# A change to a kernel

A Trainium2 kernel in raw Bass. Each change is traced through the code before it is run; then its result is given, and at the end why.

## The inputs

From the reference program:

~~~python
kernel_name = 'mk_gps_d1_gnn_r8_0906a6'
~~~

The reference program's inputs, by name, type and shape:

~~~text
x: float32 [12500, 256]
src: int32 [212500]
dst: int32 [212500]
L0_gnn_W1: float32 [256, 128]
L0_gnn_b1: float32 [128]
L0_gnn_W2: float32 [128, 256]
L0_gnn_b2: float32 [256]
L0_mix_W_qk: float32 [2, 256, 256]
L0_mix_b_qk: float32 [2, 256]
L0_mix_W_v: float32 [256, 256]
L0_mix_b_v: float32 [256]
L0_mix_gamma: float32 [256]
L0_mix_beta: float32 [256]
L0_ffn_attention_mask: float32 [8, 1, 1, 512]
L0_ffn_wr: float32 [256, 1]
L0_ffn_br: float32 [1]
L0_ffn_w1: float32 [256, 1024]
L0_ffn_b1: float32 [1024]
L0_ffn_w2: float32 [1024, 256]
L0_ffn_b2: float32 [256]
~~~

## The kernel

This version passes the check below. Parts that the changes do not touch are left out, as marked.

~~~python
import concourse.bass as bass
from concourse import mybir
from contextlib import ExitStack
import math
def gps_layer_kernel(nc, x, src, dst, W1, b1, W2, b2, W_qk, b_qk, W_v, b_v, gamma, beta, attention_mask, wr, br,
                     w1, fb1, w2, fb2, out):
    f32, bf16, i32, i16 = mybir.dt.float32, mybir.dt.bfloat16, mybir.dt.int32, mybir.dt.int16
    ALU, ACT, AX = mybir.AluOpType, mybir.ActivationFunctionType, mybir.AxisListType
    ds = bass.ds
    P = 128
    N, D = x.shape
    F = W1.shape[1]
    HID = w1.shape[1]
# ... lines 14 to 19 stand in the diff
    PAIR = 2 * HALF
    PAIRS = 4 * math.ceil(math.ceil(E / (PAIR * P)) / 4)
    SUB = 32
# ... lines 23 to 31 left out
    ROW = PAIR * P
# ... lines 33 to 36 left out
    GROUP = 14
    GROUPS = TILES // GROUP
    DEG_GROUPS = 4
    UNITS = PAIRS // UNIT // DEG_GROUPS
# ... lines 41 to 45 left out
    KSEL = max(1, int(0.5 * N)) - 1
# ... lines 47 to 53 left out
    with ctx:
        def sb(name, shape, dt=f32):
            return ctx.enter_context(nc.sbuf_tensor(name, shape, dt))
        def sem(name):
            return ctx.enter_context(nc.semaphore(name))
        table = [nc.dram_tensor(f"table{i}", [TILES * P, F], f32).ap() for i in range(2)]
        base_rows = nc.dram_tensor("base_rows", [TILES * P, D], f32).ap()
        xs = sb("xs", [P, TILES, D])
        acc = sb("acc", [P, TILES + 1, F])
# ... lines 63 to 67 left out
        ident = sb("ident", [P, P])
        rstd = sb("rstd", [P, TILES])
        nmr = sb("nmr", [P, TILES])
        dinv = sb("dinv", [P, TILES])
        wts = sb("wts", [P, TILES])
        ctl = sb("ctl", [1, PAIRS + 1, 4], i32)
        gW1 = folded[:, 0:KD * F].rearrange("p (k f) -> p k f", k=KD)
        Pmix, rest = folded[:, KD * F:KD * (F + D)].rearrange("p (k d) -> p k d", k=KD), KD * (F + D)
        gW2, crow, wrrow = (folded[:, rest + i * D:rest + (i + 1) * D] for i in range(3))
        from_base, below_base = (folded[:, rest + 3 * D + i * P:rest + 3 * D + (i + 1) * P] for i in range(2))
        b1row = sb("b1row", [P, F])
        fb2row = sb("fb2row", [P, D])
        fb1col = sb("fb1col", [P, KH])
        brcol = sb("brcol", [P, 1])
        wide = sb("wide", [1, 1], i32)
        epscol = sb("epscol", [P, 1])
        base_col = sb("base_col", [P, 2 * PAIRS])
        sm = sb("sm", [P, 64])
# ... lines 86 to 88 left out
        def carve(*dims, dt=f32, start=None):
            if start is not None:
                at[0] = start
            n = math.prod(dims)
            words = n if dt not in (bf16, i16) else n // 2
            v = arena[:, at[0]:at[0] + words]
            at[0] += words
            assert at[0] <= ARENA, at[0]
            if dt != f32:
                v = v.bitcast(dt)
            names = " ".join("abcd"[:len(dims)])
            sizes = {"abcd"[i]: dims[i] for i in range(len(dims))}
            return v if len(dims) == 1 else v.rearrange(f"p ({names}) -> p {names}", **sizes)
# ... lines 102 to 122 left out
        S_even = carve(2, HALF, P)
# ... lines 124 to 128 left out
        Wq = xn
# ... lines 130 to 140 left out
        bvrow = carve(D)
        assert at[0] <= ARENA - 2 * HALF * P
        def S_of(layer, par, h):
# ... lines 144 to 156 stand in the diff
        eq = carve(TILES)
        colsum = carve(TILES)
        BITS = 3
        CAND = (1 << BITS) - 1
        ROUNDS = [(b, min(BITS, 31 - b)) for b in range(0, 31, BITS)][::-1]
        part = carve(CAND)
        cand = carve(CAND)
# ... lines 164 to 166 left out
        before = carve(TILES)
# ... lines 168 to 191 left out
        rrow = accf[0:1, 4 * ROW:4 * ROW + 26 * PAIRS].rearrange("p (r n) -> p r n", r=13)
        low_row = rrow[:, 5, PAIRS:PAIRS + ALL_UNITS]
        low_of = carve(ALL_UNITS, start=ARENA - PAIRS)
        steps32 = carve(SUBS * TILES, start=ARENA - PAIRS - SUBS * TILES)
# ... lines 196 to 207 stand in the diff
        def h1_slot(n):
            return bank[XT_BUFS + n % H1_SLOTS][:, 0:F]
        s_tail_zero = sem("x_tail_zeroed")
        s_xtail = sem("x_tail_loaded")
# ... lines 212 to 248 left out
        s_gath = [[sem(f"gathered{h}_{k}") for k in range(HALF // 2)] for h in range(4)]
        s_S = [[sem(f"S_ready{i}_{h}") for h in range(2)] for i in range(2)]
        s_sum = [[sem(f"visit_summed{i}_{h}") for h in range(2)] for i in range(2)]
        s_fl = [[sem(f"visit_added{i}_{h}") for h in range(2)] for i in range(2)]
# ... lines 253 to 266 left out
        s_mET = sem("mix_exps_transposed")
        s_mEe = sem("mix_exps_evacuated")
        s_mG = sem("mix_sums_ready")
# ... lines 270 to 282 stand in the diff
        s_var = sem("ff_variance_ready")
        s_sd = sem("ff_deviation_ready")
        s_ln = sem("ff_ln_ready")
        s_lT = sem("ff_ln_transposed")
        s_lTe = sem("ff_lnT_evacuated")
        s_h = sem("ff_hidden_halves_ready")
        s_H = sem("ff_gelu_halves_ready")
        s_y = sem("ff_rows_ready")
        s_yb = sem("ff_rows_biased")
        s_base = sem("base_rows_ready")
        s_basew = sem("base_rows_written")
        s_wd = sem("weighted_rows_ready")
        s_part = sem("selection_partials")
        s_cnt = sem("selection_counts")
# ... lines 297 to 303 left out
        base_t = base_rows.rearrange("(t p) d -> p t d", p=P)
# ... lines 305 to 308 left out
        def bc(ap, shape):
            return ap.broadcast_to(shape)
        own_table = "the kernel's own control table holds no other"
        def within(eng, value, least, most):
            return eng.snap(nc.s_assert_within(value, least, most, skip_runtime_bounds_check_because=own_table))
        def control_words(engine_type, g, first, n):
            _, words = nc.values_load_multi_w_load_instructions(
# ... lines 316 to 318 left out
        def places(eng, word):
            return [(within(eng, (word >> (16 * h + 7)) & (P - 1), 0, TILES - 1),
                     within(eng, (word >> (16 * h)) & (P - 1), 0, P - 1)) for h in range(2)]
        def next_turns(eng, word):
            return [within(eng, (word >> (16 + 8 * h)) & (P - 1), 0, P - 1) for h in range(2)]
# ... lines 324 to 329 stand in the diff
            begin = eng.snap(begin)
            windows = [within(eng, (word >> (8 * h)) & 0xFF, 1, TILES) for h in range(2)]
            return [(begin, windows[0]), (eng.snap(begin + windows[0] + 1), windows[1])]
        @block.sync
        def _(sp):
# ... lines 335 to 343 left out
            def load_x(g):
                tiles = slice(g * GROUP, min((g + 1) * GROUP, TILES - 1))
                sp.dma_start(xs[:, tiles, :], x_tiles[:, tiles, :]).then_inc(s_x[g], 16)
# ... lines 347 to 351 left out
            sp.wait_ge(s_tail_zero, 1)
            sp.dma_start(xs[0:LAST, TILES - 1, :], x[(TILES - 1) * P:N, :]).then_inc(s_xtail, 16)
            sp.dma_start(gW2[:, :], W2).then_inc(s_small, 16)
            sp.dma_start(b1row[:, :], row(b1)).then_inc(s_small, 16)
            sp.dma_start(crow[:, :], row(b2)).then_inc(s_small, 16)
            sp.dma_start(wrrow[:, :], row(wr.rearrange("d o -> (d o)"))).then_inc(s_small, 16)
            sp.dma_start(fb2row[:, :], row(fb2)).then_inc(s_small, 16)
            sp.dma_start(brcol[:, :], row(br)).then_inc(s_small, 16)
# ... lines 360 to 365 left out
            for first, past in TABLE1_PARTS:
                sp.wait_ge(s_hAe, past)
                sp.dma_start(table_t[0][:, first:past, :], acc[:, first:past, :]).then_inc(s_tab1, 16)
            with sp.Fori(0, TILES) as t:
                sp.wait_ge(s_fin, t + 1)
                sp.dma_start(table_t[1][:, ds(t, 1), :], acc[:, ds(t, 1), :]).then_inc(s_tab2, 16)
            sp.wait_ge(s_mixed, 1)
# ... lines 373 to 389 stand in the diff
                if j in STORED_BY_ACT:
                    continue
# ... lines 392 to 406 left out
        def _(pool):
            pool.memset(dst_rows_i[0:PAIRS, EDGES_IN_LAST:ROW], PAD_NODE).then_inc(s_pad, 1)
            pool.memset(src_rows_i[0:PAIRS, EDGES_IN_LAST:ROW], 0).then_inc(s_pad, 1)
            pool.memset(xs[:, TILES - 1, :], 0.0).then_inc(s_tail_zero, 1)
            pool.memset(ident[:, :], 0.0).then_inc(s_issue, 1)
# ... lines 412 to 429 left out
            pool.tensor_scalar(q_by_lane, lanes32[:, 0:WIN * LANE], float(SUB), None, ALU.mult).then_inc(s_const, 1)
# ... lines 431 to 437 left out
            def gather_layer(layer):
                for gg in range(sets):
                    pool.wait_ge(s_idx, layer * sets + gg + 1)
                    for i in range(SETS):
                        for h in range(2):
                            pool.wait_ge(s_sum[layer][h], gg * SETS + i + 1)
# ... lines 444 to 455 left out
            pool.wait_ge(s_tab1, 16 * len(TABLE1_PARTS))
            gather_layer(0)
# ... lines 458 to 463 stand in the diff
            for e in range(2):
                for b in range(PAIR // 4):
# ... lines 466 to 469 left out
                    act.activation(to[:, :, 4 * b:4 * b + 4], view, ACT.Copy).then_inc(s_eTe, 1)
            def evacuate_x(n):
# ... lines 472 to 474 left out
                act.activation(xTA[:, n % XT_BUFS, :], bank[n % XT_BUFS][:, 0:D], ACT.Copy).then_inc(s_TAe, 1)
            def evacuate_h1(n):
# ... lines 477 to 481 left out
                act.activation(acc[:, n, :], h1_slot(n), ACT.Copy, scale=both[:, n:n + 1]).then_inc(s_hAe, 1)
            def deviations(g):
                act.wait_ge(s_mvA, g + 1)
                act.activation(rstd[:, g * GROUP:(g + 1) * GROUP], ssq, ACT.Sqrt, bias=epscol[:, 0:1],
                               scale=1.0 / D).then_inc(s_sdA, 1)
# ... lines 487 to 501 left out
            act.dma_start(Wk, W_qk[1].rearrange("(k p) e -> p k e", p=P)).then_inc(s_mz, 16)
            act.dma_start(Wv, W_v.rearrange("(k p) e -> p k e", p=P)).then_inc(s_mz, 16)
            act.dma_start(bvrow, row(b_v)).then_inc(s_mz, 16)
            def mix(t, n):
                act.wait_ge(s_mG, t + 1)
                for j in range(2):
                    tile = 2 * t + j if isinstance(t, int) else act.snap(t * 2 + j)
                    last = act.activation(xn[:, j, :], xs[:, ds(tile, 1), :].rearrange("p a d -> p (a d)"), ACT.Identity,
                                          bias=nmr[:, ds(tile, 1)], scale=rstd[:, ds(tile, 1)])
                last.then_inc(s_mxn, 1)
                act.wait_ge(s_mT, t + 1)
                act.activation(xT.rearrange("p k n -> p (k n)"), pT[:, :], ACT.Copy).then_inc(s_mTe, 1)
                act.wait_ge(s_mb, t + 1)
                act.activation(sm[:, 22:24], sm[:, 20:22], ACT.Exp)
                for k in range(KD):
                    last = act.activation(ET[:, k, 0:n], pK[:, 2 * k * P:2 * k * P + n], ACT.Exp, bias=sm[:, 24 + k:25 + k],
                                          accum_out=sm[:, 26 + k:27 + k])
                last.then_inc(s_mE, 1)
                act.wait_ge(s_mET, t + 1)
                act.activation(En.rearrange("p j k n -> p (j k n)"), pE[:, :], ACT.Copy).then_inc(s_mEe, 1)
            with act.Fori(0, TWOS - 1) as t:
# ... lines 523 to 529 stand in the diff
            act.wait_ge(s_m3, 2)
            act.activation(sm[:, 34:36], sm[:, 32:34], ACT.Sqrt, bias=epscol[:, 0:1]).then_inc(s_m2, 1)
# ... lines 532 to 559 stand in the diff
                    last = act.activation(xs[:, t, :], xs[:, t, :], ACT.Copy, scale=selw[:, t:t + 1])
                last.then_inc(s_wsel, 1)
# ... lines 562 to 565 left out
        def _(pe):
# ... lines 567 to 571 left out
            def transpose_edges(e):
                pe.wait_ge((s_rowsf, s_srcf)[e], 1)
                rows = (dst_rows, src_rows)[e]
# ... lines 575 to 729 left out
            pe.wait_ge(s_mz, 16 * 3)
            pe.sem_inc(s_mG, 1)
            def pair_of_layer_1(gg, par, mixing, last_pair=False):
# ... lines 733 to 735 left out
                _, extra = control_words(mybir.EngineType.PE, g, 1, 2)
# ... lines 737 to 750 left out
            for c in range(KD):
                for k in range(KD):
# ... lines 753 to 759 stand in the diff
                                               ident[:, :])
            last.then_inc(s_m1, 1)
# ... lines 762 to 780 left out
                    pair_of_layer_1(gg, par, False)
            for par in range(2):
# ... lines 783 to 828 stand in the diff
                g = gg * 2 + par
# ... lines 830 to 878 stand in the diff
            def link(ins):
                steps[0] += 1
                ins.then_inc(s_dve, 1)
                dve.wait_ge(s_dve, steps[0])
            dve.memset(epscol[:, :], EPS)
            dve.wait_ge(s_mean, 1)
            dve.tensor_tensor(gW1[:, :, :], gW1[:, :, :], bc(bank[4][:, 0:F].rearrange("p (a f) -> p a f", a=1), [P, KD, F]),
                              ALU.subtract).then_inc(s_w1c, 1)
# ... lines 887 to 896 left out
            def stats_of_tile(n):
                if n % GROUP == 0:
                    dve.wait_ge(s_x[n // GROUP], 16)
                if n == TILES - 1:
                    dve.wait_ge(s_xtail, 16)
                return dve.bn_stats(statsA[:, n % GROUP, :], xs[:, n, :])
            def sums_of_stats(last):
# ... lines 904 to 910 left out
                dve.sem_inc(s_mvA, 1)
            def scales_of_group(g):
# ... lines 913 to 916 left out
                dve.tensor_tensor(both[:, gs], rstd[:, gs], dinv[:, gs], ALU.mult).then_inc(s_both, 1)
# ... lines 918 to 922 left out
            m_r, done_r, one_r = rrow[:, 5, 0:PAIRS], rrow[:, 6, 0:PAIRS], rrow[:, 7, 0:PAIRS]
# ... lines 924 to 981 left out
            def control_table():
# ... lines 983 to 987 left out
                link(dve.memset(one_r, 1.0))
                link(dve.tensor_tensor(span_i, hi_r, lo_r, ALU.subtract))
# ... lines 990 to 995 stand in the diff
                link(dve.memset(flag_r, 0.0))
                link(dve.tensor_tensor(flag_r[:, 0:PAIRS + 1], rel_r[:, 1:PAIRS + 2], rel_r[:, 0:PAIRS + 1], ALU.subtract))
# ... lines 998 to 1116 left out
                def step(ins):
                    k[0] += 1
                    ins.then_inc(s_mch, 1)
                    dve.wait_ge(s_mch, t * 5 + k[0])
# ... lines 1121 to 1174 left out
            dve.wait_ge(s_mu, TWOS)
# ... lines 1176 to 1188 left out
            dve.sem_inc(s_m3, 1)
# ... lines 1190 to 1202 left out
            dve.tensor_tensor(crow[:, :], crow[:, :], pT[:, 0:D], ALU.add).then_inc(s_mixed, 1)
# ... lines 1204 to 1208 left out
            flags, = control_words(mybir.EngineType.DVE, PAIRS, 1, 1)
            tend, _ = stage(dve, flags, 0)
            dve.wait_ge(s_fl[0][1], PAIRS)
# ... lines 1212 to 1280 stand in the diff
                    dve.wait_ge(s_fl[1][1], g1)
                    build_main(1, 0, g1, 1, turns[1])
            def prepare_selection():
# ... lines 1284 to 1292 left out
            pair_of_layer_2(0)
            with dve.Fori(1, PAIRS - 1) as g:
                pair_of_layer_2(g)
# ... lines 1296 to 1316 stand in the diff
            link(dve.tensor_tensor(wts[:, TILES - 1:TILES], wts[:, TILES - 1:TILES], lower[:, LAST:LAST + 1], ALU.mult))
            link(dve.tensor_tensor(wts[:, TILES - 1:TILES], wts[:, TILES - 1:TILES], sm[:, 57:58], ALU.add))
# ... lines 1319 to 1325 stand in the diff
            link(dve.tensor_scalar(ws, wts[:, :], sm[:, 58:59], None, ALU.mult))
            link(dve.tensor_tensor(ws[:, TILES - 1:TILES], ws[:, TILES - 1:TILES], lower[:, LAST:LAST + 1], ALU.mult))
            link(dve.tensor_tensor(ws[:, TILES - 1:TILES], ws[:, TILES - 1:TILES], sm[:, 57:58], ALU.add))
            for i, (b, n) in enumerate(ROUNDS):
# ... lines 1330 to 1332 left out
                for c in range(m):
                    last = dve.tensor_scalar(reach[:, c, :], ws, cand[:, c:c + 1], 0.0, ALU.is_ge, ALU.add,
# ... lines 1335 to 1343 stand in the diff
            link(dve.tensor_scalar(key, key, sm[:, 58:59], None, ALU.mult))
            thr = key
            link(dve.tensor_scalar(gt, wts[:, :], thr, 0.0, ALU.is_gt, ALU.add, accum_out=sm[:, 51:52]))
            link(dve.memset(colsum, 0.0))
# ... lines 1348 to 1362 stand in the diff
                    last = dve.scalar_tensor_tensor(slots[i][:, j, :], xs[:, t, :], selw[:, t:t + 1],
                                                    slots[i][:, j, :], ALU.mult, ALU.add)
# ... lines 1365 to 1370 left out
            for i in range(STEPS):
                dve.wait_ge(s_tl[i], 16)
                first = selected_rows(i)
                if i == STEPS - 1:
                    first.then_inc(s_tf, 1)
# ... lines 1376 to 1380 left out
def kernel(**inputs):
# ... lines 1382 to 1386 left out
    arrays, args = {}, []
    for name in _INS:
        a = _np.ascontiguousarray(inputs[name])
        arrays[f"in_{name}_dram"] = a
        args.append(nc.dram_tensor(f"in_{name}_dram", a.shape, _mybir.dt.from_np(a.dtype), kind="ExternalInput").ap())
    for i, (shape, dtype) in enumerate(_OUTS):
        dt = _mybir.dt.from_np(_np.dtype(dtype))
        args.append(nc.dram_tensor(f"out_{i}_dram", shape, dt, kind="ExternalOutput").ap())
# ... lines 1395 to 1398 left out
~~~

## The check

Each version is built for the chip and then run in the instruction-level simulator with its race detector on. The run must end, and the outputs must be finite and agree with the reference within bounds. A version can fail by a data race, a semaphore race, a deadlock, NaN or inf, wrong values, a read of memory that it has not written, or a refusal by the build. The simulator fills memory that was never written with NaN and refuses most reads of bytes that still belong to an earlier tile. The race detector takes semaphore waits and drains, with what follows from them, as order. Queue order serves between TensorE's matmuls and transposes, except in the row-tile case below; on another engine it does not order a compute instruction's write after an earlier compute instruction's read, whatever the distance. It also counts as data races, when nothing orders them, two engines on one PSUM bank and 32-partition quadrant, reads included; two matmuls from different row tiles of one tiling mode into one bank and quadrant; and two Pool instructions in which different Q7 cores both read or both write the same 16 partitions, the cores being counted from each operand's start partition. A wait on an engine's compute instruction covers its earlier compute instructions. Most reads of SBUF or PSUM bytes last written under another tensor's name are refused, padding included.

## Change 1, to the kernel above

~~~diff
--- before.py
+++ after.py
@@ -14,6 +14,7 @@
     E = src.shape[0]
     TILES = math.ceil(N / P)
     TWOS = TILES // 2
+    LAST_TWO = TWOS - 1
     LAST = N - (TILES - 1) * P
     KD, KH = D // P, HID // P
     HALF = 8
@@ -144,13 +145,22 @@
             return (S_odd if layer == 0 and par == 1 else S_even)[:, h]
         fw1 = carve(KD, HID, start=after_S)
         fw2 = carve(KH, D)
-        xnD = gW1[:, :, :].rearrange("p k f -> p (k f)")
-        x1 = carve(D)
-        ln = carve(D)
-        base = carve(D)
-        aggs = carve(F)
-        H = carve(KH, P)
-        T3 = H[:, KH - 3:KH, :]
+        H_rows = carve(KH - 1, 2 * P)
+        aggT = H_rows[:, 0, :]
+        xsT = H_rows[:, 1:1 + KD, :]
+        ln = H_rows[:, 1 + KD:1 + 2 * KD, :]
+        lnT = H_rows[:, 1 + 2 * KD:1 + 3 * KD, :]
+        assert KH == 2 + 3 * KD and 2 * P == D
+        H_last_row = gW1[:, :, :].rearrange("p k f -> p (k f)")
+        aggs = [carve(F), b1row[:, :]]
+        xn_rows = xs[:, TILES - 2:TILES, :]
+        x_end = S_even.rearrange("p h c n -> p (h c n)")[:, 0:2 * D].rearrange("p (j d) -> p j d", j=2)
+        H_end_row = S_even.rearrange("p h c n -> p (h c n)")[:, 2 * D:2 * D + 2 * P]
+        assert 2 * D + 2 * P <= HALF * P
+        def H_of(h, two=None):
+            if h < KH - 1:
+                return H_rows[:, h, :]
+            return H_end_row if isinstance(two, int) and two == LAST_TWO else H_last_row
         ones_m = carve(P, start=0)
         lower = carve(P)
         gt = carve(TILES)
@@ -196,12 +206,15 @@
         stats = sb("stats", [P, 6])
         stats2 = sb("stats2", [P, 2, 6])
         mv = sb("mv", [P, 2])
+        mv2 = sb("mv2", [P, 2, 2])
         bank = [ctx.enter_context(nc.psum_tensor(f"bank{i}", [P, 512], f32)) for i in range(8)]
         def visit_sum(layer, par, h):
             return bank[(4, 6)[h] if layer == 0 and par == 1 else h][:, 0:F]
         pT, pK, pE, pG = bank[2], bank[3], bank[2], bank[5]
-        pY1, pY = bank[3], bank[4]
-        pH = [bank[5], bank[6]]
+        pY1, pY, pA = bank[3], [bank[4], bank[5]], bank[6]
+        pH = [bank[5], bank[6], bank[2], bank[3]]
+        pCount, pBefore, pOver = bank[0], bank[1], bank[6]
+        unused_product = bank[7][:, 2 * P:2 * P + D]
         pDeg = bank[7]
         both = wts
         ramp2 = bank[7][:, 0:2 * P]
@@ -270,13 +283,13 @@
         s_mu = sem("mix_sums_added")
         s_mch2 = sem("mix_sum_chain")
         s_mz = sem("mix_weights_loaded")
-        s_wq = sem("query_weights_loaded")
         s_m1, s_m2, s_m3 = sem("lambda_pe"), sem("lambda_evacuated"), sem("lambda_dve")
         s_mixed = sem("mixer_folded")
         s_fw = sem("ff_weights_loaded")
         s_aggs = sem("agg_scaled")
         s_dxn = sem("ff_xn_ready")
         s_dT = sem("ff_first_transposed")
+        s_routed = sem("ff_rows_routed")
         s_dTe = sem("ff_first_evacuated")
         s_y1 = sem("mixed_rows_ready")
         s_dch = sem("ff_vector_chain")
@@ -324,6 +337,11 @@
         def stage(eng, word, k):
             rel = eng.snap(word >> (8 * k))
             return within(eng, rel & 0x7F, 0, TILES - 1), eng.snap((rel >> 7) & 1)
+        def half_of_two(eng, word, k):
+            step, flag = stage(eng, word, k)
+            odd = eng.snap(step & 1)
+            two = within(eng, step >> 1, 0, TWOS - 1)
+            return two, within(eng, step - odd, 0, TILES - 2), eng.snap(flag & (1 - odd)), eng.snap(flag & odd)
         def extra_steps(eng, engine_type, g, word):
             begin = nc.values_load(ctl[0:1, ds(g, 1), 3:4].rearrange("p a c -> p (a c)"), engines=[engine_type],
                                    min_val=0, max_val=2 * (TILES + 1) * PAIRS)
@@ -373,17 +391,23 @@
             sp.dma_start(fw1, w1.rearrange("(k p) h -> p k h", p=P)).then_inc(s_fw, 16)
             sp.dma_start(fw2, w2.rearrange("(k p) d -> p k d", p=P)).then_inc(s_fw, 16)
             sp.sem_inc(s_basew, 16)
-            with sp.Fori(0, TILES) as t:
-                sp.wait_ge(s_base, t + 1)
-                sp.dma_start(base_t[:, ds(t, 1), :], base.rearrange("p (a d) -> p a d", a=1)).then_inc(s_basew, 16)
-            sp.wait_ge(s_basew, 16 * (TILES + 1))
+            with sp.Fori(0, LAST_TWO) as two:
+                sp.wait_ge(s_base, two + 1)
+                t = sp.snap(two * 2)
+                sp.dma_start(base_t[:, ds(t, 2), :], xs[:, ds(t, 2), :]).then_inc(s_basew, 16)
+            sp.wait_ge(s_tail_zero, 2)
+            sp.dma_start(x_end[:, 0, :], x[(TILES - 2) * P:(TILES - 1) * P, :]).then_inc(s_xtail, 16)
+            sp.dma_start(x_end[0:LAST, 1, :], x[(TILES - 1) * P:N, :]).then_inc(s_xtail, 16)
+            sp.wait_ge(s_base, TWOS)
+            sp.dma_start(base_t[:, TILES - 2:TILES, :], xs[:, TILES - 2:TILES, :]).then_inc(s_basew, 16)
+            sp.wait_ge(s_basew, 16 * (TWOS + 1))
             def load_base(i):
                 sp.dma_start(slots[i], base_t[:, i * HG:(i + 1) * HG, :]).then_inc(s_tl[i], 16)
             for i in range(acc_slots + 1):
                 load_base(i)
             sp.wait_ge(s_part, 1)
             load_base(acc_slots + 1)
-            sp.wait_ge(s_wd, TILES)
+            sp.wait_ge(s_wd, TWOS)
             for i in range(acc_slots + 2, SLOTS):
                 load_base(i)
             for j in range(STEPS):
@@ -458,6 +482,8 @@
             next_indices(0)
             pool.wait_ge(s_tab2, 16 * TILES)
             gather_layer(1)
+            pool.wait_ge(s_sum[1][0], PAIRS + 2)
+            pool.memset(x_end, 0.0).then_inc(s_tail_zero, 1)
         @block.scalar
         def _(act):
             act.dma_start(gW1[:, :, :], W1.rearrange("(k p) f -> p k f", p=P)).then_inc(s_w1, 16)
@@ -523,7 +549,7 @@
                 mix(t, 2 * P)
             mix(TWOS - 1, P + LAST)
             act.wait_ge(s_mG, TWOS + 1)
-            act.dma_start(Wq, W_qk[0].rearrange("(k p) e -> p k e", p=P)).then_inc(s_wq, 16)
+            act.dma_start(Wq, W_qk[0].rearrange("(k p) e -> p k e", p=P)).then_inc(s_mz, 16)
             for i, (dsts, srcs) in enumerate(((GT, pT), (WqT, pK))):
                 act.wait_ge(s_m1, i + 1)
                 act.activation(dsts.rearrange("p k d -> p (k d)"), srcs[:, :], ACT.Copy).then_inc(s_m2, 1)
@@ -532,28 +558,38 @@
             act.wait_ge(s_m1, 4)
             act.activation(Pmix[:, :, :].rearrange("p k d -> p (k d)"), pG[:, :], ACT.Copy).then_inc(s_m2, 1)
             act.wait_ge(s_mixed, 1)
-            def ff_xn(t):
-                act.activation(xnD, xs[:, ds(t, 1), :].rearrange("p a d -> p (a d)"), ACT.Identity,
-                               bias=nmr[:, ds(t, 1)], scale=rstd[:, ds(t, 1)]).then_inc(s_dxn, 1)
-            def ff_of_tile(t, following):
-                act.wait_ge(s_dT, t + 1)
-                act.activation(T3.rearrange("p k n -> p (k n)"), pT[:, 0:3 * P], ACT.Copy).then_inc(s_dTe, 1)
+            def ff_xn(t, rows):
+                for j in range(2):
+                    tile = t + j if isinstance(t, int) else act.snap(t + j)
+                    last = act.activation(xn_rows[:, j, :], rows(tile), ACT.Identity, bias=nmr[:, ds(tile, 1)],
+                                          scale=rstd[:, ds(tile, 1)])
+                last.then_inc(s_dxn, 1)
+            def x_of(tile):
+                return xs[:, ds(tile, 1), :].rearrange("p a d -> p (a d)")
+            def ff_of_two(two, following):
+                act.wait_ge(s_dT, two + 1)
+                act.activation(aggT, pA[:, 0:2 * P], ACT.Copy)
+                act.activation(xsT.rearrange("p k n -> p (k n)"), pT[:, :], ACT.Copy).then_inc(s_dTe, 1)
                 if following is not None:
-                    ff_xn(following)
-                act.wait_ge(s_var, t + 1)
-                act.activation(sm[:, 40:41], mv[:, 1:2], ACT.Sqrt, bias=epscol[:, 0:1]).then_inc(s_sd, 1)
-                act.wait_ge(s_lT, t + 1)
-                act.activation(T3[:, 0:KD, :].rearrange("p k n -> p (k n)"), pT[:, 0:D], ACT.Copy).then_inc(s_lTe, 1)
+                    ff_xn(following, x_of)
+                act.wait_ge(s_var, two + 1)
+                act.activation(sm[:, 40:42], mv2[:, :, 1], ACT.Sqrt, bias=epscol[:, 0:1]).then_inc(s_sd, 1)
+                act.wait_ge(s_lT, two + 1)
+                act.activation(lnT.rearrange("p k n -> p (k n)"), pT[:, :], ACT.Copy).then_inc(s_lTe, 1)
+                act.wait_ge(s_routed, two + 1)
                 for half in range(2):
-                    act.wait_ge(s_h, t * 2 + (half + 1))
+                    act.wait_ge(s_h, two * 2 + (half + 1))
                     for k in range(half * (KH // 2), (half + 1) * (KH // 2)):
-                        last = act.activation(H[:, k, :], pH[half][:, (k % 4) * P:(k % 4 + 1) * P],
+                        last = act.activation(H_of(k, two), pH[k // 2][:, (k % 2) * 2 * P:(k % 2 + 1) * 2 * P],
                                               ACT.Gelu_apprx_tanh, bias=fb1col[:, k:k + 1])
                     last.then_inc(s_H, 1)
-            ff_xn(0)
-            with act.Fori(0, TILES - 1) as t:
-                ff_of_tile(t, act.snap(t + 1))
-            ff_of_tile(TILES - 1, None)
+            ff_xn(0, x_of)
+            with act.Fori(0, LAST_TWO - 1) as two:
+                ff_of_two(two, act.snap(two * 2 + 2))
+            ff_of_two(LAST_TWO - 1, None)
+            act.wait_ge(s_xtail, 16 * 3)
+            ff_xn(TILES - 2, lambda tile: x_end[:, tile - (TILES - 2), :])
+            ff_of_two(LAST_TWO, None)
             act.wait_ge(s_sel, 1)
             for i in range(STEPS):
                 for t in range(i * HG + ON_DVE, (i + 1) * HG):
@@ -753,7 +789,7 @@
                     last = nc.tensor.transpose(pT[:, k * D + c * P:k * D + (c + 1) * P], Gs[:, c, k * P:(k + 1) * P],
                                                ident[:, :])
             last.then_inc(s_m1, 1)
-            pe.wait_ge(s_wq, 16)
+            pe.wait_ge(s_mz, 16 * 4)
             for c in range(KD):
                 for k in range(KD):
                     last = nc.tensor.transpose(pK[:, c * D + k * P:c * D + (k + 1) * P], Wq[:, k, c * P:(c + 1) * P],
@@ -783,46 +819,54 @@
                 pair_of_layer_1(PAIRS // 2 - 1, par, False, last_pair=(par == 1))
             pe.wait_ge(s_mixed, 1)
             pe.wait_ge(s_fw, 32)
-            def ff_1(t):
-                pe.wait_ge(s_dxn, t + 1)
-                pe.wait_ge(s_aggs, t + 1)
-                nc.tensor.transpose(pT[:, 0:P], aggs, ident[:, :])
-                for k in range(KD):
-                    last = nc.tensor.transpose(pT[:, (k + 1) * P:(k + 2) * P], xnD[:, k * P:(k + 1) * P], ident[:, :])
+            def ff_1(two):
+                pe.wait_ge(s_dxn, two + 1)
+                pe.wait_ge(s_aggs, two + 1)
+                for j in range(2):
+                    nc.tensor.transpose(pA[:, j * P:(j + 1) * P], aggs[j], ident[:, :])
+                    for k in range(KD):
+                        last = nc.tensor.transpose(pT[:, (2 * k + j) * P:(2 * k + j + 1) * P],
+                                                   xn_rows[:, j, k * P:(k + 1) * P], ident[:, :])
                 last.then_inc(s_dT, 1)
-            def ff_mixed(t):
-                pe.wait_ge(s_dTe, t + 1)
-                nc.tensor.matmul(pY1[:, 0:D], T3[:, 0, :], gW2[:, :], start=True, stop=False)
-                for k in range(KD):
-                    last = nc.tensor.matmul(pY1[:, 0:D], T3[:, k + 1, :], Pmix[:, k, :], start=False,
-                                            stop=(k == KD - 1))
+            def ff_mixed(two):
+                pe.wait_ge(s_dTe, two + 1)
+                for j in range(2):
+                    nc.tensor.matmul(pY1[:, j * D:(j + 1) * D], aggT[:, j * P:(j + 1) * P], gW2[:, :], start=True, stop=False)
+                    for k in range(KD):
+                        last = nc.tensor.matmul(pY1[:, j * D:(j + 1) * D], xsT[:, k, j * P:(j + 1) * P], Pmix[:, k, :],
+                                                start=False, stop=(k == KD - 1))
                 last.then_inc(s_y1, 1)
-            def ff_2(t):
-                pe.wait_ge(s_ln, t + 1)
-                for k in range(KD):
-                    last = nc.tensor.transpose(pT[:, k * P:(k + 1) * P], ln[:, k * P:(k + 1) * P], ident[:, :])
+            def ff_2(two):
+                pe.wait_ge(s_ln, two + 1)
+                for j in range(2):
+                    for k in range(KD):
+                        last = nc.tensor.transpose(pT[:, (2 * k + j) * P:(2 * k + j + 1) * P],
+                                                   ln[:, j, k * P:(k + 1) * P], ident[:, :])
                 last.then_inc(s_lT, 1)
-            def ff_hidden_of(t, first, past):
+            def ff_hidden_of(two, first, past):
                 if first == 0:
-                    pe.wait_ge(s_lTe, t + 1)
+                    pe.wait_ge(s_lTe, two + 1)
+                    pe.wait_ge(s_yb, two + 1)
                 for h in range(first, past):
                     for k in range(KD):
-                        last = nc.tensor.matmul(pH[h // 4][:, (h % 4) * P:(h % 4 + 1) * P],
-                                                fw1[:, k, h * P:(h + 1) * P], T3[:, k, :],
+                        last = nc.tensor.matmul(pH[h // 2][:, (h % 2) * 2 * P:(h % 2 + 1) * 2 * P],
+                                                fw1[:, k, h * P:(h + 1) * P], lnT[:, k, :],
                                                 start=(k == 0), stop=(k == KD - 1))
                     if h % (KH // 2) == KH // 2 - 1:
                         last.then_inc(s_h, 1)
-            def ff_hidden(t, half):
-                ff_hidden_of(t, half * (KH // 2), (half + 1) * (KH // 2))
-            def ff_3_of(t, first, past):
-                pe.wait_ge(s_H, t * 2 + (first // (KH // 2) + 1))
-                for h in range(first, past):
-                    last = nc.tensor.matmul(pY[:, 0:D], H[:, h, :], fw2[:, h, :], start=(h == 0), stop=(h == KH - 1))
+            def ff_hidden(two, half):
+                ff_hidden_of(two, half * (KH // 2), (half + 1) * (KH // 2))
+            def ff_3_of(two, first, past):
+                pe.wait_ge(s_H, two * 2 + (first // (KH // 2) + 1))
+                for j in range(2):
+                    for h in range(first, past):
+                        last = nc.tensor.matmul(pY[j][:, 0:D], H_of(h, two)[:, j * P:(j + 1) * P], fw2[:, h, :],
+                                                start=(h == 0), stop=(h == KH - 1))
                 if past == KH:
                     last.then_inc(s_y, 1)
-            def ff_3(t, half):
-                ff_3_of(t, half * (KH // 2), (half + 1) * (KH // 2))
-            def of_tile(flag, stage_of, *args):
+            def ff_3(two, half):
+                ff_3_of(two, half * (KH // 2), (half + 1) * (KH // 2))
+            def when(flag, stage_of, *args):
                 with pe.If(flag > 0):
                     stage_of(*args)
             def pair_of_layer_2(gg, par, last_pair=False):
@@ -830,49 +874,55 @@
                 gg1 = held(gg * 32 + (32 + 32 * (PAIRS // 2)))
                 g1 = held(g + 1)
                 flags, extra = control_words(mybir.EngineType.PE, g, 1, 2)
-                (t0, f0), (t1, f1) = (stage(pe, flags, k) for k in range(2))
+                (two0, _, begins, ends), (two1, _, _, ended) = (half_of_two(pe, flags, k) for k in range(2))
                 extra_visits(1, gg1, g, par, extra, last_pair)
                 visit(1, gg1, g1, 2 * par,
-                      {1: lambda: of_tile(f1, ff_3, t1, 0), 4: lambda: of_tile(f1, ff_3, t1, 1),
-                       6: lambda: of_tile(f0, ff_1, t0)}, last_pair)
+                      {1: lambda: when(ended, ff_hidden, two1, 0),
+                       3: lambda: (when(ended, ff_hidden, two1, 1), when(ends, ff_mixed, two0))}, last_pair)
                 visit(1, gg1, g1, 2 * par + 1,
-                      {0: lambda: of_tile(f0, ff_mixed, t0), 4: lambda: of_tile(f0, ff_2, t0),
-                       6: lambda: of_tile(f0, ff_hidden, t0, 0)}, last_pair)
-                of_tile(f0, ff_hidden, t0, 1)
+                      {1: lambda: when(ended, ff_3, two1, 0), 2: lambda: when(ends, ff_2, two0),
+                       3: lambda: (when(ended, ff_3, two1, 1), when(begins, ff_1, two0))}, last_pair)
             with pe.Fori(0, PAIRS // 2 - 1) as gg:
                 for par in range(2):
                     pair_of_layer_2(gg, par)
             for par in range(2):
                 pair_of_layer_2(PAIRS // 2 - 1, par, last_pair=(par == 1))
             flags, = control_words(mybir.EngineType.PE, PAIRS, 1, 1)
-            (tend, _), (t1, f1) = (stage(pe, flags, k) for k in range(2))
-            with pe.If(f1 > 0):
-                ff_3(t1, 0)
-                ff_3(t1, 1)
-            with pe.If(tend + 1 < TILES):
-                with pe.Fori(tend, TILES - 1) as t:
-                    ff_1(t)
-                    ff_mixed(t)
-                    ff_2(t)
-                    ff_hidden(t, 0)
-                    ff_hidden(t, 1)
-                    ff_3(t, 0)
-                    ff_3(t, 1)
-            ff_1(TILES - 1)
-            ff_mixed(TILES - 1)
-            ff_2(TILES - 1)
-            ff_hidden(TILES - 1, 0)
+            tend, _ = stage(pe, flags, 0)
+            two1, _, _, ended = half_of_two(pe, flags, 1)
+            with pe.If(ended > 0):
+                for half in range(2):
+                    ff_hidden(two1, half)
+                for half in range(2):
+                    ff_3(two1, half)
+            with pe.If(tend + 2 < TILES):
+                with pe.Fori(tend, TILES - 2) as step:
+                    two = pe.snap(step >> 1)
+                    odd = pe.snap(step & 1)
+                    with pe.If(odd > 0):
+                        ff_mixed(two)
+                        ff_2(two)
+                        for half in range(2):
+                            ff_hidden(two, half)
+                        for half in range(2):
+                            ff_3(two, half)
+                    with pe.Else():
+                        ff_1(two)
+            ff_1(LAST_TWO)
+            ff_mixed(LAST_TWO)
+            ff_2(LAST_TWO)
+            ff_hidden(LAST_TWO, 0)
             for i in range(1 + len(ROUNDS)):
                 pe.wait_ge(s_part, i + 1)
-                nc.tensor.matmul(bank[2][:, 0:CAND], ones_m, part, start=True, stop=True).then_inc(s_cnt, 1)
+                nc.tensor.matmul(pCount[:, 0:CAND], ones_m, part, start=True, stop=True).then_inc(s_cnt, 1)
                 if i < 2:
-                    ff_hidden_of(TILES - 1, KH // 2 + 2 * i, KH // 2 + 2 * i + 2)
+                    ff_hidden_of(LAST_TWO, KH // 2 + 2 * i, KH // 2 + 2 * i + 2)
                 elif i - 2 < KH // 2:
-                    ff_3_of(TILES - 1, 2 * (i - 2), 2 * (i - 2) + 2)
+                    ff_3_of(LAST_TWO, 2 * (i - 2), 2 * (i - 2) + 2)
             pe.wait_ge(s_part, 2 + len(ROUNDS))
-            nc.tensor.matmul(bank[2][:, 0:TILES], ones_m, eq, start=True, stop=True)
-            nc.tensor.matmul(bank[3][:, 0:TILES], lower, eq, start=True, stop=True)
-            nc.tensor.matmul(bank[4][:, 0:1], ones_m, sm[:, 51:52], start=True, stop=True).then_inc(s_cnt, 1)
+            nc.tensor.matmul(pCount[:, 0:TILES], ones_m, eq, start=True, stop=True)
+            nc.tensor.matmul(pBefore[:, 0:TILES], lower, eq, start=True, stop=True)
+            nc.tensor.matmul(pOver[:, 0:1], ones_m, sm[:, 51:52], start=True, stop=True).then_inc(s_cnt, 1)
         @block.vector
         def _(dve):
             steps = [0]
@@ -990,6 +1040,10 @@
                 link(dve.tensor_scalar(span_i, span_i, 7, None, ALU.arith_shift_right))
                 link(dve.tensor_scalar(cnt_r, span_i, 1.0, None, ALU.add))
                 link(dve.tensor_tensor_scan(done_r[:, ::-1], m_r[:, ::-1], m_r[:, ::-1], 1e9, ALU.min, ALU.min))
+                even_i = rrow[:, 4, 0:PAIRS].bitcast(i32)
+                link(dve.tensor_copy(even_i, done_r))
+                link(dve.tensor_scalar(even_i, even_i, P - 2, None, ALU.bitwise_and))
+                link(dve.tensor_copy(done_r, even_i))
                 link(dve.memset(rel_r, 0.0))
                 link(dve.memset(ctl[:, :, :], 0))
                 link(dve.tensor_tensor_scan(rel_r[:, 2:PAIRS + 2], one_r, done_r, 0.0, ALU.add, ALU.min))
@@ -1212,69 +1266,78 @@
             builds_of_pair(1, 0)
             with dve.Fori(tend, TILES) as t:
                 finish_layer_1(t)
+            dve.sem_inc(s_yb, 1)
             dve.wait_ge(s_tab2, 16 * TILES)
-            class Chain:
-                PER = 7
-                def __init__(self, k=0):
-                    self.k = k
-                def step(self, t, ins):
-                    self.k += 1
-                    assert self.k <= Chain.PER
+            def ff_1(t):
+                for j in range(2):
+                    tile = t + j if isinstance(t, int) else dve.snap(t + j)
+                    last = dve.tensor_scalar(aggs[j], acc[:, ds(tile, 1), :].rearrange("p a f -> p (a f)"),
+                                             dinv[:, ds(tile, 1)], None, ALU.mult)
+                last.then_inc(s_aggs, 1)
+            NORM_STEPS = 7
+            def ff_norm(two, t, rows=None):
+                rows = xs[:, ds(t, 2), :] if rows is None else rows
+                k = [0]
+                def step(ins):
+                    k[0] += 1
                     ins.then_inc(s_dch, 1)
-                    dve.wait_ge(s_dch, t * Chain.PER + self.k)
-            def ff_1(t, ch):
-                ch.step(t, dve.tensor_scalar(aggs, acc[:, ds(t, 1), :].rearrange("p a f -> p (a f)"), dinv[:, ds(t, 1)],
-                                             None, ALU.mult))
-                dve.sem_inc(s_aggs, 1)
-                ch.step(t, dve.tensor_tensor(x1, xs[:, ds(t, 1), :].rearrange("p a f -> p (a f)"), crow[:, :],
-                                             ALU.add))
+                    dve.wait_ge(s_dch, two * NORM_STEPS + k[0])
+                tiles = [t, t + 1] if isinstance(t, int) else [t, dve.snap(t + 1)]
+                each = [xs[:, ds(tile, 1), :].rearrange("p a d -> p (a d)") for tile in tiles]
+                dve.wait_ge(s_y1, two + 1)
+                step(dve.tensor_tensor(xs[:, ds(t, 2), :], rows, bc(crow.rearrange("p (a d) -> p a d", a=1), [P, 2, D]),
+                                       ALU.add))
+                step(dve.tensor_tensor(xs[:, ds(t, 2), :], xs[:, ds(t, 2), :],
+                                       pY1[:, :].rearrange("p (a d) -> p a d", a=2), ALU.add))
                 dve.sem_inc(s_passed, 1)
-            def ff_norm(t, ch):
-                dve.wait_ge(s_y1, t + 1)
-                ch.step(t, dve.tensor_tensor(x1, x1, pY1[:, 0:D], ALU.add))
-                ch.step(t, dve.bn_stats(stats[:, :], x1))
+                for j in range(2):
+                    last = dve.bn_stats(stats2[:, j, :], each[j])
+                step(last)
                 dve.sem_inc(s_passed, 1)
-                dve.bn_aggr(mv[:, :], stats[:, :]).then_inc(s_var, 1)
-                dve.wait_ge(s_sd, t + 1)
-                ch.step(t, dve.reciprocal(sm[:, 41:42], sm[:, 40:41]))
-                dve.tensor_scalar(ln, x1, mv[:, 0:1], sm[:, 41:42], ALU.subtract, ALU.mult).then_inc(s_ln, 1)
-            def ff_route(t, ch):
-                dve.wait_ge(s_ln, t + 1)
-                dve.wait_ge(s_basew, t * 16 + 16)
-                dve.tensor_tensor(base, x1, ln, ALU.add).then_inc(s_base, 1)
-                dve.wait_ge(s_base, t + 1)
-                ch.step(t, dve.tensor_tensor_reduce(out=x1, in0=ln, in1=wrrow[:, :], scale=1.0, scalar=0.0,
-                                                    op0=ALU.mult, op1=ALU.add, accum_out=sm[:, 42:43]))
-                ch.step(t, dve.tensor_tensor(sm[:, 43:44], sm[:, 42:43], brcol[:, :], ALU.add))
-                dve.tensor_copy(wts[:, ds(t, 1)], sm[:, 43:44])
-                assert ch.k == Chain.PER
-            def ff_3(t):
-                rows = xs[:, ds(t, 1), :].rearrange("p a f -> p (a f)")
-                dve.wait_ge(s_y, t + 1)
-                dve.tensor_tensor(rows, pY[:, 0:D], fb2row[:, :], ALU.add).then_inc(s_yb, 1)
-                dve.wait_ge(s_yb, t + 1)
-                dve.tensor_scalar(rows, rows, sm[:, 43:44], None, ALU.mult).then_inc(s_wd, 1)
-            def ff_route_and_3(t):
-                ff_route(t, Chain(Chain.PER - 2))
-                ff_3(t)
+                for j in range(2):
+                    last = dve.bn_aggr(mv2[:, j, :], stats2[:, j, :])
+                last.then_inc(s_var, 1)
+                dve.wait_ge(s_sd, two + 1)
+                step(dve.reciprocal(sm[:, 42:44], sm[:, 40:42]))
+                for j in range(2):
+                    last = dve.tensor_scalar(ln[:, j, :], each[j], mv2[:, j, 0:1], sm[:, 42 + j:43 + j], ALU.subtract, ALU.mult)
+                last.then_inc(s_ln, 1)
+                dve.wait_ge(s_ln, two + 1)
+                dve.tensor_tensor(xs[:, ds(t, 2), :], xs[:, ds(t, 2), :], ln, ALU.add).then_inc(s_base, 1)
+                for j in range(2):
+                    step(dve.tensor_tensor_reduce(out=unused_product, in0=ln[:, j, :], in1=wrrow[:, :], scale=1.0, scalar=0.0,
+                                                  op0=ALU.mult, op1=ALU.add, accum_out=sm[:, 44 + j:45 + j]))
+                dve.sem_inc(s_routed, 1)
+                assert k[0] == NORM_STEPS - 1
+                dve.tensor_tensor(wts[:, ds(t, 2)], sm[:, 44:46], bc(brcol[:, 0:1], [P, 2]), ALU.add).then_inc(s_dch, 1)
+            def ff_3(two, t):
+                dve.wait_ge(s_y, two + 1)
+                dve.wait_ge(s_basew, two * 16 + 32)
+                dve.wait_ge(s_dch, two * NORM_STEPS + NORM_STEPS)
+                tiles = [t, t + 1] if isinstance(t, int) else [t, dve.snap(t + 1)]
+                each = [xs[:, ds(tile, 1), :].rearrange("p a f -> p (a f)") for tile in tiles]
+                for rows, product in zip(each, pY):
+                    last = dve.tensor_tensor(rows, product[:, 0:D], fb2row[:, :], ALU.add)
+                last.then_inc(s_yb, 1)
+                dve.wait_ge(s_yb, two + 2)
+                for tile, rows in zip(tiles, each):
+                    last = dve.tensor_scalar(rows, rows, wts[:, ds(tile, 1)], None, ALU.mult)
+                last.then_inc(s_wd, 1)
             def pair_of_layer_2(g, last=False):
                 g1, g3 = (g + 1, g + 3) if isinstance(g, int) else (dve.snap(g + 1), dve.snap(g + 3))
                 now, flags, extra = control_words(mybir.EngineType.DVE, g, 0, 3)
                 at_places, turns = places(dve, now), next_turns(dve, flags)
-                (t0, f0), (t1, f1) = (stage(dve, flags, k) for k in range(2))
-                ch = Chain()
+                (two0, t0, begins, ends), (two1, t1, _, ended) = (half_of_two(dve, flags, k) for k in range(2))
                 extra_visits(1, 0, g, at_places, extra)
-                with dve.If(f1 > 0):
-                    ff_route(t1, Chain(Chain.PER - 2))
-                with dve.If(f0 > 0):
-                    ff_1(t0, ch)
+                with dve.If(begins > 0):
+                    ff_1(t0)
+                with dve.If(ends > 0):
+                    ff_norm(two0, t0)
                 add_main(1, 0, 0, at_places[0], g3)
                 if not last:
                     build_main(1, 0, g1, 0, turns[0])
-                with dve.If(f1 > 0):
-                    ff_3(t1)
-                with dve.If(f0 > 0):
-                    ff_norm(t0, ch)
+                with dve.If(ended > 0):
+                    ff_3(two1, t1)
                 dve.wait_ge(s_fl[1][0], g1)
                 add_main(1, 0, 1, at_places[1], g3)
                 if not last:
@@ -1296,21 +1359,22 @@
             prepare_selection()
             pair_of_layer_2(PAIRS - 1, last=True)
             flags, = control_words(mybir.EngineType.DVE, PAIRS, 1, 1)
-            (tend, _), (t1, f1) = (stage(dve, flags, k) for k in range(2))
+            tend, _ = stage(dve, flags, 0)
+            two1, t1, _, ended = half_of_two(dve, flags, 1)
             dve.wait_ge(s_fl[1][1], PAIRS)
-            with dve.If(f1 > 0):
-                ff_route_and_3(t1)
-            def leftover(t, before):
-                ch = Chain()
-                ff_1(t, ch)
-                if before is not None:
-                    ff_3(before)
-                ff_norm(t, ch)
-                ff_route(t, ch)
-            leftover(tend, None)
-            with dve.If(tend + 1 < TILES):
-                with dve.Fori(tend + 1, TILES) as t:
-                    leftover(t, t - 1)
+            with dve.If(ended > 0):
+                ff_3(two1, t1)
+            with dve.If(tend + 2 < TILES):
+                with dve.Fori(tend, TILES - 2) as step:
+                    odd = dve.snap(step & 1)
+                    two, t = dve.snap(step >> 1), within(dve, step - odd, 0, TILES - 2)
+                    with dve.If(odd > 0):
+                        ff_norm(two, t)
+                        ff_3(two, t)
+                    with dve.Else():
+                        ff_1(t)
+            ff_1(TILES - 2)
+            ff_norm(LAST_TWO, TILES - 2, x_end)
             key, add_bits, rb = (sm[:, c:c + 1] for c in (52, 53, 54))
             key_i, add_i, cand_i = key.bitcast(i32), add_bits.bitcast(i32), cand.bitcast(i32)
             link(dve.memset(key_i, 0))
@@ -1319,7 +1383,7 @@
             link(dve.tensor_scalar(eq, wts[:, :], 0.0, 0.0, ALU.is_ge, ALU.add, accum_out=part[:, 0:1]))
             dve.sem_inc(s_part, 1)
             dve.wait_ge(s_cnt, 1)
-            link(dve.tensor_scalar(sm[:, 55:56], bank[2][:, 0:1], float(KSEL), None, ALU.is_ge))
+            link(dve.tensor_scalar(sm[:, 55:56], pCount[:, 0:1], float(KSEL), None, ALU.is_ge))
             link(dve.tensor_scalar(sm[:, 58:59], sm[:, 55:56], 2.0, -1.0, ALU.mult, ALU.add))
             link(dve.tensor_scalar(sm[:, 56:57], sm[:, 55:56], float(KSEL - (N - KSEL + 1)), float(N - KSEL + 1),
                                    ALU.mult, ALU.add))
@@ -1335,9 +1399,9 @@
                                              accum_out=part[:, c:c + 1])
                 last.then_inc(s_part, 1)
                 if i == KH // 2 + 3:
-                    ff_3(TILES - 1)
+                    ff_3(LAST_TWO, TILES - 2)
                 dve.wait_ge(s_cnt, i + 2)
-                link(dve.tensor_scalar(cand[:, 0:m], bank[2][:, 0:m], sm[:, 56:57], 0.0, ALU.is_ge, ALU.add,
+                link(dve.tensor_scalar(cand[:, 0:m], pCount[:, 0:m], sm[:, 56:57], 0.0, ALU.is_ge, ALU.add,
                                        accum_out=rb))
                 link(dve.tensor_scalar(add_i, rb, float(1 << b), None, ALU.mult))
                 link(dve.tensor_tensor(key_i, key_i, add_i, ALU.bitwise_or))
@@ -1348,15 +1412,15 @@
             link(dve.tensor_scalar(eq, wts[:, :], thr, None, ALU.is_equal))
             dve.sem_inc(s_part, 1)
             dve.wait_ge(s_cnt, 2 + len(ROUNDS))
-            link(dve.tensor_copy(colsum, bank[2][:, 0:TILES]))
+            link(dve.tensor_copy(colsum, pCount[:, 0:TILES]))
             link(dve.tensor_tensor_scan(before, colsum, zer, 0.0, ALU.add, ALU.add))
             link(dve.tensor_tensor(before, before, colsum, ALU.subtract))
-            link(dve.tensor_tensor(before, before, bank[3][:, 0:TILES], ALU.add))
-            link(dve.tensor_scalar(sm[:, 59:60], bank[4][:, 0:1], -1.0, float(KSEL), ALU.mult, ALU.add))
+            link(dve.tensor_tensor(before, before, pBefore[:, 0:TILES], ALU.add))
+            link(dve.tensor_scalar(sm[:, 59:60], pOver[:, 0:1], -1.0, float(KSEL), ALU.mult, ALU.add))
             link(dve.scalar_tensor_tensor(selw, before, sm[:, 59:60], eq, ALU.is_lt, ALU.mult))
             link(dve.tensor_tensor(selw, selw, gt, ALU.add))
             dve.sem_inc(s_sel, 1)
-            dve.wait_ge(s_wd, TILES)
+            dve.wait_ge(s_wd, TWOS)
             def selected_rows(i):
                 for j in range(ON_DVE):
                     t = i * HG + j
~~~

### Trace

1. The hunks, in order.
- `LAST_TWO`: a new Python constant.
- Arena: `x1, ln, base, aggs, H` become `H_rows` with `aggT`, `xsT`, `ln`, `lnT` inside it. `H_last_row` is gW1, `aggs[1]` is b1row, `xn_rows` is the last two tiles of xs, and `x_end` and `H_end_row` lie in S_even.
- Banks: pY=[4,5], pA=6, pH=[5,6,2,3], pCount=0, pBefore=1, pOver=6, `unused_product` in bank 7 columns 256:512. `mv2` is new.
- Semaphores: `s_wq` goes into `s_mz`; `s_routed` is new.
- `half_of_two`: registers for the two, its tile and its begin/end flags.
- SP: base stores of two tiles out of xs, and two reloads of x into `x_end`.
- Pool: a wait on `s_sum[1][0]` and a memset of `x_end`.
- ACT, PE, DVE: the feed-forward over 256 rows, in steps `begins`, `ends`, `ended`.
- Control table: `done_r` is rounded down to even. Selection: counts in the new banks.

2. Space. The asserts give KH=8, D=256, KD=2; the transpose of aggs gives F=128. Old words: 256·3+128+1024=1920. New: 7·256+128=1920. No growth. gW1 is KD·F=256 words, exactly 2P.

3. Schedule. `done_r` is masked with 126. The old tail ran tile TILES-1 unconditionally, so rel was at most TILES-1. `mix(TWOS - 1, P + LAST)` fits an even TILES, so the new maximum is TILES-2. Step 2k needs done at least 2k+2, so both tiles of the two are complete. Steps are consecutive, so `ended` (previous step odd) never meets `ends` (current step odd). If tend is odd, the tail starts with the norm branch on both PE and DVE; if tend=TILES-2, both skip the loop. `even_i` uses row 4 of rrow; the lines that name that row's other use are left out.

4. Could `xn_rows` destroy x? ACT's `ff_xn(0)` overwrites tiles TILES-2 and TILES-1. Their mix reads on ACT increment `s_mxn`, PE transposes, and ACT waits `s_mT`; `s_mixed` follows. For later twos ACT rewrites only after `wait_ge(s_dT, two + 1)`, when PE has read them. The originals come back through `x_end`. DVE writes xs of the last two only after `s_y1`, which follows PE's transposes of `xn_rows`. Closed.

5. Is S_even free for `x_end`? DVE's `g3` waits `s_sum[1][0]` for g+3 after visit g, so PAIRS+2 is the last visit, g=PAIRS-1. Pool waits exactly that, zeroes, and raises `s_tail_zero` to 2. SP waits 2 and loads both tiles: `s_xtail` goes 16 to 48 and ACT waits 48. DVE reads `x_end` after `s_y1`, which follows `s_dxn`, which follows ACT's wait. `x_end` plus `H_end_row` take 768 words of the 1024 in h=0. Where the slots and the selection arrays lie against S_even is left out.

6. Shared DMA semaphore. The Trainium skill's DMA page warns that two DMAs in flight on one semaphore can meet a wait early. `ff_3(0)` waits `s_basew` 32 = 16 + store 0. Store 1 needs `s_base` 2, from `ff_norm(1)`, which DVE issues after `ff_3(0)` has passed its wait. In the tail each `ff_norm` is followed by its `ff_3`. Last: 16·LAST_TWO+32 = 16(TWOS+1). Closed. The two x loads are awaited by their total only.

7. Overlays in `H_rows`. aggT=row 0, xsT=1,2, ln=3,4, lnT=5,6. Gelu half 0 writes rows 0 to 3. Does PE still read lnT? Yes, for half 1, but those are rows 5,6. Row 3 is ln tile 0: PE's reads end at `s_lT`, DVE's at `s_routed`, both awaited. Half 1 writes 4,5,6 and the last row after `s_h` 2·two+2, when all lnT reads are done. For the next two, ACT writes aggT after `s_dT`, whose transposes PE issues after `ff_3(two1, 1)`, and PE matmuls complete in order. DVE's new ln comes after a later `s_y1`. `H_of` picks `H_end_row` only for the integer LAST_TWO, on both ACT and PE.

8. Banks over one two.
- `ff_1` writes 6 and 2: the old readers are Gelu halves, behind `s_H`. At two 0, `s_mixed` and `s_aggs` cover the mixer and the layer-0 sums.
- `ff_mixed` writes 3: old reader Gelu half 1, behind `s_H`. Its two groups in bank 3 are sequential, so the second start clears bits of a finished group.
- `ff_2` writes 2 after `s_ln`, past ACT's xsT copy.
- `ff_hidden` writes 5,6,2,3. Bank 5 was read by DVE's `ff_3` of the previous two: `s_yb` starts at 1 and that call brings it to two+1, which PE waits. Bank 3's reads precede `s_ln`; bank 2's precede `s_lTe`.
- ACT reads 5,6 while PE writes 2,3; then PE writes 4,5 while ACT reads 2,3. Disjoint.
- The visits of layer 1 use 0,1. Bank 7 in this phase is touched by DVE in the printed lines only, and ramp2 ends at column 256.
- Selection banks 0 and 1 are reused after DVE's `s_part`; bank 6 after `s_H`.

9. Deadlock. In an `ends` pair DVE stops in `ff_norm` at `s_y1` before adding visit 0. PE runs `ff_mixed` at slot 3 of that visit; its S was built in the previous pair and its sum bank freed there. `s_dTe` needs `ff_1`, from an earlier pair. In an `ended` pair DVE waits `s_y` after adding visit 0 and building the next; PE reaches `ff_3(two1, 1)` in visit 1, whose S exists. `ff_1` stands after it and DVE has already scaled aggs. At the end, PE finishes `ff_3_of` at i=5 and DVE waits for it at i=7. No cycle.

10. DVE chain. Steps are add, add, stats, reciprocal, two reduces = 6, matching the assert; the wts add is the seventh. `ff_3` waits 7·two+7 before it reads wts. `mv2` and `sm[42:44]` are rewritten only after the `s_ln` wait. `bn_aggr` follows a waited `bn_stats`. After the final `ff_norm`, wts is read behind the wait on the linked memset, which covers the earlier add. b1row's reads in layer-1 finishing come before `s_tab2`, awaited before `aggs[1]` is written.

11. `s_mz`: PE waits 48 first; the fourth load is issued after `s_mG` TWOS+1, past that wait, and 64 is then awaited. `s_passed` has no waiter in the printed lines.

12. Operand legality. `tensor_tensor_reduce` writes fp32 to PSUM from two SBUF inputs; the adds with pY and pY1 have one PSUM input each; ACT reads `mv2[:, :, 1]` with step 2. Moving width is 256 and each output stays in one bank. `dve.Else()`, `pe.Else()` and `1 - odd` depend on the builder, which the printed lines do not settle.

13. Weighing. No fault appears in the printed lines. The riskiest new access is the reuse of the last xs tiles and S_even, closed by `pool.wait_ge(s_sum[1][0], PAIRS + 2)`, `act.wait_ge(s_xtail, 16 * 3)` and DVE's wait on `s_y1`. What remains is unseen placement (rrow row 4, slots against S_even). The forecast is a pass.

Verdict before the run: it passes the check (chance of passing: 76 in 100).

### Result

The version produced NaN or inf.

~~~text
NonfiniteError: xs has 10253 nonfinite elements, 31.2896728515625%
~~~

## Trying a fix

The message counts 10253 nonfinite elements of `xs`, 31.29 percent, so the operand has 32768 elements: one 128 by 256 tile. Before the rounds, two linked lines multiply `wts[:, TILES-1:TILES]` by a column of `lower` and add `sm[:, 57:58]`, likely a huge negative number on padding rows. `ff_3(LAST_TWO, TILES - 2)` runs in a later round. Its changed line scales rows by `wts[:, ds(tile, 1)]`, so padding rows likely overflow where their value is large enough; a whole-row NaN would give a multiple of 256. The old line used `sm[:, 43:44]`, which selection never altered. Step 10 checked the order of that read, not its value. A repair can keep the unmasked weights until `ff_3`; `sm[:, 44:46]` already holds the sums they come from.

~~~diff
--- before.py
+++ after.py
@@ -1275,5 +1275,5 @@
                                              dinv[:, ds(tile, 1)], None, ALU.mult)
                 last.then_inc(s_aggs, 1)
-            NORM_STEPS = 7
+            NORM_STEPS = 8
             def ff_norm(two, t, rows=None):
                 rows = xs[:, ds(t, 2), :] if rows is None else rows
@@ -1309,6 +1309,7 @@
                                                   op0=ALU.mult, op1=ALU.add, accum_out=sm[:, 44 + j:45 + j]))
                 dve.sem_inc(s_routed, 1)
+                step(dve.tensor_tensor(sm[:, 44:46], sm[:, 44:46], bc(brcol[:, 0:1], [P, 2]), ALU.add))
                 assert k[0] == NORM_STEPS - 1
-                dve.tensor_tensor(wts[:, ds(t, 2)], sm[:, 44:46], bc(brcol[:, 0:1], [P, 2]), ALU.add).then_inc(s_dch, 1)
+                dve.tensor_copy(wts[:, ds(t, 2)], sm[:, 44:46]).then_inc(s_dch, 1)
             def ff_3(two, t):
                 dve.wait_ge(s_y, two + 1)
@@ -1321,6 +1322,6 @@
                 last.then_inc(s_yb, 1)
                 dve.wait_ge(s_yb, two + 2)
-                for tile, rows in zip(tiles, each):
-                    last = dve.tensor_scalar(rows, rows, wts[:, ds(tile, 1)], None, ALU.mult)
+                for j, rows in enumerate(each):
+                    last = dve.tensor_scalar(rows, rows, sm[:, 44 + j:45 + j], None, ALU.mult)
                 last.then_inc(s_wd, 1)
             def pair_of_layer_2(g, last=False):
~~~

The biased weights stay in `sm[:, 44:46]`, and selection masks only the copy in `wts`, so padding rows are scaled by finite numbers. Seven awaited steps and the copy make eight increments per two, as `NORM_STEPS` now says. The next `ff_norm` rewrites the columns only after `ff_3` and several awaited vector steps. The remaining risk is a hidden fault: a left-out use of these columns, or the placement of slots over `H_end_row`. A pass is likely. Chance of passing: 83 in 100.

The patched version passed the check.

The run confirms that scaling by the unmasked weights ends the nonfinite elements; the patched version was not run on a chip. What `sm[:, 57:58]` holds remains the try's guess at a left-out line. The patch cures the fault and keeps the delayed `ff_3`, at the price of one more vector instruction and one more wait per two. Moving only the call `ff_3(LAST_TWO, TILES - 2)` ahead of the masking would deadlock: DVE would wait there for the last `s_y`, which PE raises at i=5, behind `pe.wait_ge(s_part, i + 1)`, and DVE raises `s_part` that far only in the rounds.

## Why change 1 failed

A delayed reader gets what its operand holds when it runs, not what was computed for it. The router weight and the selection's masked key share `wts`, and the last `ff_3` stands at `i == KH // 2 + 3`, after the masking. Before the change a private scratch column kept the weight until that call.

On a chip the same arithmetic would run, but each lane keeps its own row and rows past N are not results. Likely only the checker objects; not run.

The trace in hindsight. Step 10 went wrong. It noted that `ff_3` waits before it reads `wts`, and closed the array with "After the final `ff_norm`, wts is read behind the wait on the linked memset", which treats only order. It never asked what `wts` holds when the delayed `ff_3` reads it. Step 9 even placed that call at i=7, and no step joined the two facts.

The printed context shows both linked writes to `wts[:, TILES - 1:TILES]` ahead of `for i, (b, n) in enumerate(ROUNDS)`, and the diff shows the changed multiplier. Following the last call of `ff_3` would have shown a masked value used as a weight. The waits there are satisfied, so the order checks could not reveal it.

Step 13's "No fault appears in the printed lines" is false: the masking writes, the changed multiplier and the delayed call are all printed. It named the reuse of xs and S_even as the riskiest access; the moved read of `wts` was riskier.

To carry over. When a change replaces a private scratch operand by a shared array, list every write to that array up to the latest call of the reader, deferred calls included, and check the value on padded rows as well as the order.
